# Transformer block: causal multi-head attention followed by a mixed feed-forward network

A Trainium2 kernel in raw Bass, and a series of changes to it. Each change is traced through the code, then its result is given.

The attention part runs five engine programs side by side and orders them only by named semaphores. The tensor engine transposes the weights and inputs in nine groups, then steps through 20 slots per head, issuing score, maximum, value and projection products into PSUM. The scalar engine takes exponentials and high parts, the vector engine takes low parts, row maxima and reciprocals, gpsimd builds masks, forms the low part of the probabilities and adds scaled outputs into `acc`, and the sync engine moves operands by DMA. Double and triple buffers such as `probs`, `probs_h` and `max_ps` are reused behind counts of head, chunk, pair or unit. A feed-forward part with dense, expert and rotation branches then follows in the same style.

## The inputs

The reference program's inputs, by name, type and shape:

~~~text
L0_attn_x: float32 [1, 2048, 128]
L0_attn_Wqkv: float32 [1536, 128]
L0_attn_Wo: float32 [128, 512]
L0_ffn_ln_g: float32 [128]
L0_ffn_ln_b: float32 [128]
L0_ffn_aw1: float32 [128, 512]
L0_ffn_ab1: float32 [512]
L0_ffn_aw2: float32 [512, 128]
L0_ffn_ab2: float32 [128]
L0_ffn_gate_w: float32 [128, 6]
L0_ffn_gate_b: float32 [6]
L0_ffn_ew1: float32 [6, 128, 256]
L0_ffn_eb1: float32 [6, 256]
L0_ffn_ew2: float32 [6, 256, 128]
L0_ffn_eb2: float32 [6, 128]
L0_ffn_gens: float32 [4, 128, 128]
L0_ffn_gc_w: float32 [256, 1]
L0_ffn_gc_b: float32 [1]
~~~

## The kernel

This version passes the check below. Parts that the changes do not touch are left out, as marked.

~~~python
from contextlib import ExitStack
import concourse.bass as bass
from concourse import mybir
F32 = mybir.dt.float32
F32R = mybir.dt.float32r
BF16 = mybir.dt.bfloat16
I32 = mybir.dt.int32
ALU = mybir.AluOpType
ACT = mybir.ActivationFunctionType
AX = mybir.AxisListType
P = 128
T = 2048
E = 128
H = 8
D = 64
CH = 512
NC = T // CH
NT = T // P
TPC = CH // P
NEG = -1e30
LEAD = 22
PAIRS = [2 * (c + 1) for c in range(NC)]
PAIR0 = [sum(PAIRS[:c]) for c in range(NC + 1)]
NP = PAIR0[NC]
UNIT0 = [sum(TPC * (b + 1) for b in range(c)) for c in range(NC + 1)]
NU = UNIT0[NC]
EPS = 1e-5
NA = 4
NX = 6
NXB = 2
NB = NA + NX * NXB
N_SMALL = 9
N_VEC = 5 + NB
NROT = 4
SQUARINGS = 10
HALF = NROT // 2
EARLY = 5
CHOOSE = 12
CHOOSE_TANH = 9
LOGIT_BANK = (5, 7)
EARLY_FEATURES = 3
LAG = 3
RING = 4
NORM_STEPS = (3, 5, 5, 12)
LAYER1 = [P * j if j < NA else 2 * NA * P + P * (j - NA) for j in range(NB)]
LAYER2 = [NA * P + P * j if j < NA else 2 * NA * P + NX * NXB * P + P * (j - NA) for j in range(NB)]
W_COLS = 2 * NB * P
W_PARTS = 8
TURN_AT = {1: 5, 3: 6, 5: 7, 7: 8, 9: 9, 11: 10}
SQUARE_AT = {2: 5, 4: 6, 6: 7, 8: 8, 10: 9}
PRODUCT_AT = {12: 0, 13: 1, 14: 2}
FIRST_TANH_AT = 1
FIRST_WEIGHTS_AT = 3
FEATURES_AT = {0: 2, 2: 3}
LOW_AT = {1: 2, 3: 3}
LOGITS_AT, CHOOSE_AT = 4, 5
CHOOSE_STEPS = (5, 4, 0, 4)
WEIGHTS_AT = {10: 2, 12: 3}
WEIGHTS_LOW_AT = {11: 2, 13: 3}
T_ABEL, T_SPLIT, T_ROTATE, T_NONABEL, T_GATE, T_TANH, T_MIX, T_TURN, T_NORM = 1, 3, 5, 6, 7, 8, 9, 11, 12
def ln_steps(n):
    return 3 * n + 13
# ... lines 63 to 65 left out
    i, offset = g
    return i * (2 * per) + (offset * per + local)
def plus(g, n):
    return (g[0], g[1] + n)
def index(g):
    return g[0] * 2 + g[1]
def wait(eng, sem, value):
    if not isinstance(value, int) or value > 0:
        eng.wait_ge(sem, value)
PROJECT = {0: (0, 1), 6: (1, 1), 10: (2, 1), 16: (3, 1)}
OUTPUT = {5: (3, -1), 7: (0, 0), 12: (1, 0), 19: (2, 0)}
V_HIGH, V_LOW = 15, (16, 18)
DONE = {PAIR0[c + 1] + 2: (c, 0) for c in range(NC)}
def due(table, p, after, h):
    for slot, (c, ahead) in table.items():
        if (slot + after) % NP == p:
            of = h + ahead - (slot + after) // NP
            if 0 <= of < H:
                return [(c, of)]
    return []
def units(p, h):
    for n in (2 * p + LEAD, 2 * p + LEAD + 1):
# ... lines 88 to 96 left out
def bank_beside(table, h, c):
    (slot, ahead), = [(s, a) for s, (of, a) in table.items() if of == c]
    pair = max((h - ahead) * NP + slot - 2, 0)
    return 1 - bank_in_turn(pair // NP, chunk_of(PAIR0, pair % NP))
def q_place(h, c):
    return (c + h % 2 if c == NC - 1 else c) * CH
def attention(nc, acc, ident, pos, qk, v_all, x, w_qkv, w_o, pe2, load_early):
    with ExitStack() as ctx:
        def sb(name, shape, dt=F32):
            return ctx.enter_context(nc.sbuf_tensor(name, shape, dt))
        def psum(name, shape, dt=F32):
            return ctx.enter_context(nc.psum_tensor(name, shape, dt))
        def sem(name):
            return ctx.enter_context(nc.semaphore(name))
# ... lines 111 to 119 left out
        q2 = sb("q2", [P, T + CH], F32R)
        k1 = sb("k1", [P, 2, T], F32R)
        k2 = sb("k2", [P, 2, T], F32R)
        probs = sb("probs", [P, 2, 2, CH])
        probs_h = sb("probs_h", [P, 3, 2, CH], F32R)
        probs_l = sb("probs_l", [P, 2, 2, CH], F32R)
        oh = sb("oh", [P, 2, CH], F32R)
        l_rows = sb("l_rows", [P, 2, CH])
        scaled = sb("scaled", [P, CH])
        m_part = sb("m_part", [P, TPC, NC])
        m_max = sb("m_max", [P, 32])
        m_turn = sb("m_turn", [P, 32])
        l_inv = sb("l_inv", [P, CH // 32])
        ident_b = sb("ident_b", [P, P], BF16)
        mask_kq = sb("mask_kq", [P, 2 * P], BF16)
        wvh, wvl = k1[:, 1, 0:CH], k1[:, 1, CH:2 * CH]
        qk_hi, qk_lo = qk[:, 0, :], qk[:, 1, :]
        sums = slice(D, P)
        x_tok = probs[:].rearrange("p b j q -> p (b j q)").rearrange("p (n e) -> p n e", e=E)
        wq_raw = acc[:, 0:12 * P].rearrange("p (n e) -> p n e", n=12)
        wo_raw = v_all[:, 0, :, :].rearrange("p t d -> p (t d)").rearrange("p (h r d) -> p h r d", h=H, r=2)
        scores = psum("scores", [P, 2, 2, CH])
        max_ps = psum("max_ps", [P, 2, CH])
        out_ps = psum("out_ps", [P, 2, CH])
        def o_ps(h, c):
            return out_ps[:, bank_in_turn(h, c), :]
        def projected_ps(h, c):
            return out_ps[:, bank_beside(PROJECT, h, c), :]
        def output_ps(h, c):
            return out_ps[:, bank_beside(OUTPUT, h, c), :]
        names = """loaded_w_qkv loaded_w_o loaded_x loaded_positions identity_made masks_made ones_beside_v_made
            rows_beside_qk_made sum_cleared maxima_cleared setup_turned setup_high_ready setup_low_ready v_projected
            v_copied v_high_ready v_low_ready qk_projected qk_positioned qk_high_ready qk_low_ready
            max_operands_moved score_operands_moved max_scores_ready tile_max_ready row_max_ready row_max_turned
            max_row_moved scores_ready probs_ready probs_high_ready probs_low_ready pv_done
            head_out_high_ready head_out_low_ready sums_turned sums_inverted inverse_turned
            output_projected output_scaled output_added""".split()
        S = {n: sem(n) for n in names}
        block = ctx.enter_context(nc.Block())
        def group(n, hi):
            if n < 3:
                if n == 2:
                    return wvh if hi else wvl
                return (wth if hi else wtl)[:, 4 * n:4 * (n + 1), :, :].rearrange("p h s d -> p (h s d)")
            if n < 7:
                return (xh if hi else xl)[:, (n - 3) * CH:(n - 2) * CH]
            return (woh if hi else wol)[:, 4 * (n - 7):4 * (n - 6), :].rearrange("p h e -> p (h e)")
        def high(n):
            return group(n, True)
        GROUPS = 3 + 4 + 2
        @block.sync
        def _(sp):
            w_rows = w_qkv.rearrange("(h s d) e -> s d h e", h=H, s=3)
            for s in range(2):
                sp.dma_start(wq_raw[s * D:(s + 1) * D, 0:H, :], w_rows[s]).then_inc(S["loaded_w_qkv"], 16)
            v_rows = w_rows[2].rearrange("d (n r) e -> r d n e", r=2)
            for r in range(2):
                sp.dma_start(wq_raw[r * D:(r + 1) * D, H:H + H // 2, :], v_rows[r]).then_inc(S["loaded_w_qkv"], 16)
            sp.dma_start(x_tok, x.rearrange("b (n p) e -> p (b n) e", p=P)).then_inc(S["loaded_x"], 16)
            for r in range(2):
                sp.dma_start(wo_raw[:, :, r, :], w_o.rearrange("e (h d) -> e h d", d=D)).then_inc(S["loaded_w_o"], 16)
            sp.dma_start(pos[:], pe2).then_inc(S["loaded_positions"], 16)
            def move(out, src, signal):
                sp.dma_start(out.bitcast(F32), src.bitcast(F32)).then_inc(S[signal], 16)
            def section(h):
                for p in range(NP):
                    for c, of in due(PROJECT, p, 1, h):
                        ks = slice(c * CH, (c + 1) * CH)
                        qs = slice(q_place(of, c), q_place(of, c) + CH)
                        if of == 1 and c == 0:
                            sp.wait_ge(S["v_projected"], NT)
                        sp.wait_ge(S["qk_high_ready"], of * NC + c + 1)
                        move(k1[0:D, of % 2, ks], qk_hi[D:P, :], "max_operands_moved")
                        move(k1[D:P, of % 2, ks], qk_hi[D:P, :], "max_operands_moved")
                        if c < NC - 1:
                            wait(sp, S["scores_ready"], (of - 1) * NP + PAIR0[c + 1])
                        else:
                            wait(sp, S["scores_ready"], (of - 2) * NP + PAIR0[c + 1])
                        move(q1[0:D, qs], qk_hi[0:D, :], "max_operands_moved")
                        sp.wait_ge(S["qk_low_ready"], of * NC + c + 1)
                        move(q1[D:P, qs], qk_lo[0:D, :], "max_operands_moved")
                        move(q2[0:D, qs], qk_hi[0:D, :], "score_operands_moved")
                        move(k2[0:D, of % 2, ks], qk_lo[D:P, :], "score_operands_moved")
                    for of, u in units(p, h):
                        c = chunk_of(UNIT0, u)
                        if u + 1 == UNIT0[c + 1]:
                            sp.wait_ge(S["row_max_turned"], of * NC + c + 1)
                            row = q2[D:D + 1, q_place(of, c):q_place(of, c) + CH].rearrange("o (r a j) -> o r a j", r=TPC, a=TPC)
                            for a in range(TPC):
                                move(row[:, :, a, :], m_turn[32 * a:32 * a + TPC, :], "max_row_moved")
            sp.wait_ge(S["rows_beside_qk_made"], 3)
            for h in range(-1, H):
                section(h)
            sp.wait_ge(S["qk_positioned"], H * NC)
            sp.wait_ge(S["max_operands_moved"], 64 * H * NC)
            sp.wait_ge(S["score_operands_moved"], 32 * H * NC)
            sp.wait_ge(S["v_low_ready"], 2 * H)
            load_early(sp)
        @block.gpsimd
        def _(pool):
            pool.memset(ident[:], 0.0).then_inc(S["identity_made"], 1)
            pool.wait_ge(S["identity_made"], 1)
            pool.affine_select(out=ident[:], in_=ident[:], compare_op=ALU.not_equal, fill=1.0, base=0,
                               pattern=[[-1, P]], channel_multiplier=1).then_inc(S["identity_made"], 1)
            pool.memset(ident_b[:], 0.0).then_inc(S["masks_made"], 1)
            pool.memset(mask_kq[:], 0.0).then_inc(S["masks_made"], 1)
            pool.wait_ge(S["masks_made"], 2)
            pool.affine_select(out=ident_b[:], in_=ident_b[:], compare_op=ALU.not_equal, fill=1.0, base=0,
                               pattern=[[-1, P]], channel_multiplier=1).then_inc(S["masks_made"], 1)
            pool.affine_select(out=mask_kq[:], in_=mask_kq[:], compare_op=ALU.is_ge, fill=NEG, base=-P,
                               pattern=[[1, 2 * P]], channel_multiplier=-1).then_inc(S["masks_made"], 1)
            pool.wait_ge(S["masks_made"], 4)
            pool.memset(q2[D:P, :].bitcast(F32), 0.0).then_inc(S["rows_beside_qk_made"], 1)
            pool.memset(k2[D:P, :, :].bitcast(F32), 0.0).then_inc(S["rows_beside_qk_made"], 1)
            pool.wait_ge(S["rows_beside_qk_made"], 2)
            pool.memset(k2[D:D + 1, :, :].bitcast(F32), 1.0).then_inc(S["rows_beside_qk_made"], 1)
            pool.wait_ge(S["rows_beside_qk_made"], 3)
            for b in range(2):
                pool.memset(v1[:, b, :, D:2 * D].bitcast(F32), 1.0).then_inc(S["ones_beside_v_made"], 1)
            pool.wait_ge(S["sum_cleared"], 1)
            def section(h):
                for p in range(NP):
                    if 0 <= h < H:
                        n = h * NP + p
                        c = chunk_of(PAIR0, p)
                        lo = CH // 2 if p == PAIR0[c + 1] - 1 else 0
                        wait(pool, S["probs_high_ready"], n + 1)
                        wait(pool, S["pv_done"], n - 1)
                        pool.tensor_tensor(probs_l[:, p % 2, :, lo:CH], probs[:, p % 2, :, lo:CH],
                                           probs_h[:, n % 3, :, lo:CH], ALU.subtract).then_inc(S["probs_low_ready"], 1)
                    for c, of in due(OUTPUT, p, 0, h):
                        qs = slice(c * CH, (c + 1) * CH)
                        pool.wait_ge(S["output_scaled"], of * NC + c + 1)
                        wait(pool, S["output_added"], of * NC + c)
                        pool.tensor_tensor(acc[:, qs], acc[:, qs], scaled[:], ALU.add).then_inc(S["output_added"], 1)
            for h in range(H + 1):
                section(h)
        @block.scalar
        def _(act):
            for n in range(GROUPS):
                act.wait_ge(S["setup_turned"], n + 1)
                act.activation(high(n), scores[:, n % 4 // 2, n % 2, :], ACT.Copy).then_inc(S["setup_high_ready"], 1)
            def section(h):
                for p in range(NP):
                    for c, of in due(DONE, p, 0, h):
                        act.wait_ge(S["pv_done"], of * NP + PAIR0[c + 1])
                        wait(act, S["output_projected"], of * NC + c - 1)
                        act.activation(oh[0:D, c % 2, :], o_ps(of, c)[0:D, :], ACT.Copy).then_inc(S["head_out_high_ready"], 1)
                    for c, of in due(PROJECT, p, 1, h):
                        n = of * NC + c
                        act.wait_ge(S["qk_positioned"], n + 1)
                        wait(act, S["max_operands_moved"], 64 * n)
                        wait(act, S["score_operands_moved"], 32 * n)
                        act.activation(qk_hi, projected_ps(of, c), ACT.Copy).then_inc(S["qk_high_ready"], 1)
                    if 0 <= h < H:
                        n = h * NP + p
                        c = chunk_of(PAIR0, p)
                        lo = CH // 2 if p == PAIR0[c + 1] - 1 else 0
                        act.wait_ge(S["scores_ready"], n + 1)
                        wait(act, S["probs_low_ready"], n - 1)
                        act.activation(probs[:, p % 2, :, lo:CH], scores[:, p % 2, :, lo:CH], ACT.Exp,
                                       scale=D ** -0.5).then_inc(S["probs_ready"], 1)
                        wait(act, S["pv_done"], n - 2)
                        act.activation(probs_h[:, n % 3, :, lo:CH], scores[:, p % 2, :, lo:CH], ACT.Exp,
                                       scale=D ** -0.5).then_inc(S["probs_high_ready"], 1)
                    if h < 0 and p < NT:
                        act.wait_ge(S["v_projected"], p + 1)
                        act.activation(v_all[:, :, p, :], scores[:, p % 4 // 2, p % 2, :].rearrange("p (h d) -> p h d", h=H),
                                       ACT.Copy).then_inc(S["v_copied"], 1)
                    if p == V_HIGH and 0 <= h + 1 < H:
                        wait(act, S["pv_done"], h * NP)
                        act.wait_ge(S["v_copied"], NT)
                        act.activation(v1[:, (h + 1) % 2, :, 0:D], v_all[:, h + 1, :, :], ACT.Copy).then_inc(S["v_high_ready"], 1)
            for h in range(-1, H + 1):
                section(h)
        @block.vector
        def _(dve):
            for n in range(GROUPS):
                dve.wait_ge(S["setup_high_ready"], n + 1)
                dve.tensor_tensor(group(n, False), scores[:, n % 4 // 2, n % 2, :], high(n), ALU.subtract).then_inc(S["setup_low_ready"], 1)
            dve.memset(acc[:], 0.0).then_inc(S["sum_cleared"], 1)
            dve.memset(m_max[:], 0.0).then_inc(S["maxima_cleared"], 1)
            dve.wait_ge(S["maxima_cleared"], 1)
            def section(h):
                for p in range(NP):
                    for c, of in due(DONE, p, 0, h):
                        n = of * NC + c
                        wait(dve, S["output_scaled"], n - 1)
                        dve.wait_ge(S["pv_done"], of * NP + PAIR0[c + 1])
                        dve.transpose(l_rows[sums, c % 2, :], o_ps(of, c)[sums, :]).then_inc(S["sums_turned"], 1)
                        dve.wait_ge(S["head_out_high_ready"], n + 1)
                        wait(dve, S["output_projected"], n - 1)
                        dve.tensor_tensor(oh[D:P, c % 2, :], o_ps(of, c)[0:D, :], oh[0:D, c % 2, :], ALU.subtract).then_inc(S["head_out_low_ready"], 1)
                    for c, of in due(PROJECT, p, 1, h):
                        n = of * NC + c
                        dve.wait_ge(S["qk_high_ready"], n + 1)
                        wait(dve, S["max_operands_moved"], 64 * n)
                        wait(dve, S["score_operands_moved"], 32 * n)
                        dve.tensor_tensor(qk_lo, projected_ps(of, c), qk_hi, ALU.subtract).then_inc(S["qk_low_ready"], 1)
                    for c, of in due(DONE, p, 1, h):
                        n = of * NC + c
                        dve.wait_ge(S["sums_turned"], n + 1)
                        wait(dve, S["inverse_turned"], n)
                        for rows in (slice(0, D), sums):
                            dve.reciprocal(l_inv[rows, :], l_rows[sums, c % 2, :].rearrange("p (b j) -> p b j", j=32)[:, :, 0]).then_inc(S["sums_inverted"], 1)
                        dve.wait_ge(S["sums_inverted"], 2 * (n + 1))
                        dve.transpose(l_rows[:, c % 2, :].rearrange("p (b j) -> p b j", j=32),
                                      l_inv[:].unsqueeze(2).to_broadcast([P, CH // 32, 32])).then_inc(S["inverse_turned"], 1)
                    for of, u in units(p, h):
                        c, r, j, width = unit_place(u)
                        if u == UNIT0[c]:
                            wait(dve, S["row_max_ready"], of * NC + c)
                        dve.wait_ge(S["max_scores_ready"], of * NU + u + 1)
                        dve.tensor_reduce(m_part[:, r, j:j + 1], max_ps[:, u % 2, 0:width], AX.X, ALU.max).then_inc(S["tile_max_ready"], 1)
                        if u + 1 == UNIT0[c + 1]:
                            n = of * NC + c
                            dve.wait_ge(S["tile_max_ready"], of * NU + u + 1)
                            wait(dve, S["row_max_turned"], n)
                            dve.tensor_reduce(m_max[:, 0:TPC], m_part[:, :, 0:c + 1], AX.X, ALU.max, negate=True).then_inc(S["row_max_ready"], 1)
                            dve.wait_ge(S["row_max_ready"], n + 1)
                            wait(dve, S["max_row_moved"], 64 * n)
                            dve.transpose(m_turn[:], m_max[:]).then_inc(S["row_max_turned"], 1)
                    for c, of in due(OUTPUT, p, 0, h):
                        n = of * NC + c
                        dve.wait_ge(S["output_projected"], n + 1)
                        dve.wait_ge(S["inverse_turned"], n + 1)
                        wait(dve, S["output_added"], n)
                        dve.tensor_tensor(scaled[:], output_ps(of, c), l_rows[:, c % 2, :], ALU.mult).then_inc(S["output_scaled"], 1)
                    for c, of in due(PROJECT, p, 0, h):
                        dve.wait_ge(S["qk_projected"], of * NC + c + 1)
                        dve.tensor_tensor(projected_ps(of, c), projected_ps(of, c), pos[:, c * CH:(c + 1) * CH], ALU.add).then_inc(S["qk_positioned"], 1)
                    if p in V_LOW and 0 <= h + 1 < H:
                        b, part = (h + 1) % 2, V_LOW.index(p)
                        ts = slice(part * NT // 2, (part + 1) * NT // 2)
                        dve.wait_ge(S["v_high_ready"], h + 2)
                        dve.tensor_tensor(v2[:, b, ts, :], v_all[:, h + 1, ts, :], v1[:, b, ts, 0:D], ALU.subtract).then_inc(S["v_low_ready"], 1)
            dve.wait_ge(S["loaded_positions"], 16)
            for h in range(-1, H + 1):
                section(h)
        @block.tensor
        def _(pe):
            pe.wait_ge(S["identity_made"], 2)
            for n in range(GROUPS):
                if n >= 4:
                    pe.wait_ge(S["setup_low_ready"], n - 3)
                if n == 0:
                    pe.wait_ge(S["loaded_w_qkv"], 64)
                if n == 3:
                    pe.wait_ge(S["loaded_x"], 16)
                if n == 7:
                    pe.wait_ge(S["loaded_w_o"], 32)
                for j in range(4):
                    if n < 3:
                        src = wq_raw[:, 4 * n + j, :]
                    elif n < 7:
                        src = x_tok[:, 4 * (n - 3) + j, :]
                    else:
                        src = wo_raw[:, 4 * (n - 7) + j, :, :].rearrange("p r d -> p (r d)")
                    last = pe.transpose(scores[:, n % 4 // 2, n % 2, j * P:(j + 1) * P], src, ident[:])
                last.then_inc(S["setup_turned"], 1)
            def project_v(n):
                if n == 0:
# ... lines 382 to 392 left out
                last.then_inc(S["qk_projected"], 1)
            def maximum(h, u):
                c, r, j, width = unit_place(u)
                if u == UNIT0[c]:
                    pe.wait_ge(S["max_operands_moved"], 64 * (h * NC + c + 1))
                wait(pe, S["tile_max_ready"], h * NU + u - 1)
                n = max(width, 2 * P)
                ks = slice(j * CH, j * CH + n)
                tile = q_place(h, c) + r * P
                last = pe.matmul(max_ps[:, u % 2, 0:n], q1[:, tile:tile + P], k1[:, h % 2, ks], start=True, stop=(j < c))
                if j == c:
                    last = pe.matmul(max_ps[:, u % 2, width - P:width], mask_kq[:, P:2 * P], ident_b[:], start=False, stop=True)
                last.then_inc(S["max_scores_ready"], 1)
            def output(h, c):
                pe.wait_ge(S["head_out_low_ready"], h * NC + c + 1)
                for part, w in enumerate((woh, wol)):
                    last = pe.matmul(output_ps(h, c), w[:, h, :], oh[:, c % 2, :], start=(part == 0), stop=(part == 1))
                last.then_inc(S["output_projected"], 1)
            def score_pair(h, p):
                c = chunk_of(PAIR0, p)
                b = h % 2
                if p == PAIR0[c]:
                    pe.wait_ge(S["max_row_moved"], 64 * (h * NC + c + 1))
                    pe.wait_ge(S["score_operands_moved"], 32 * (h * NC + c + 1))
                wait(pe, S["probs_high_ready"], h * NP + p - 1)
                for j in range(2):
# ... lines 419 to 436 left out
            def pv_pair(h, p):
                n = h * NP + p
                c = chunk_of(PAIR0, p)
                pe.wait_ge(S["probs_low_ready"], n + 1)
                if p == PAIR0[c]:
                    if p == 0:
                        pe.wait_ge(S["v_low_ready"], 2 * (h + 1))
                    take_bank(bank_in_turn(h, c), ("sums_turned", h * NC + c + 1), ("head_out_low_ready", h * NC + c + 1))
                for j in range(2):
                    kb = 2 * (p - PAIR0[c]) + j
                    diag = kb - TPC * c
                    lo = P * min(diag, 2) if diag > 0 else 0
                    hi_v = v1[:, h % 2, kb, :]
                    lo_v = v2[:, h % 2, kb, :]
                    for k, (v, rows, pr) in enumerate(((hi_v, P, probs_h[:, n % 3, j, lo:CH]),
                                                       (lo_v, D, probs_h[:, n % 3, j, lo:CH]),
                                                       (hi_v, P, probs_l[:, p % 2, j, lo:CH]))):
                        last = pe.matmul(o_ps(h, c)[0:rows, lo:CH], v, pr, start=(p == PAIR0[c] and j == 0 and k == 0),
                                         stop=(p == PAIR0[c + 1] - 1 and j == 1 and k == 2))
                last.then_inc(S["pv_done"], 1)
            def section(h):
                for p in range(NP):
                    if 0 <= h < H:
                        score_pair(h, p)
                    for of, u in units(p, h):
                        maximum(of, u)
                    for c, of in due(OUTPUT, p, 0, h):
                        take_bank(bank_beside(OUTPUT, of, c), ("output_scaled", of * NC + c + 1))
                        output(of, c)
                    for c, of in due(PROJECT, p, 0, h):
                        take_bank(bank_beside(PROJECT, of, c), ("qk_low_ready", of * NC + c + 1))
                        project(of, c)
                    if h < 0 and p < NT:
                        project_v(p)
                    if p >= 2 and 0 <= h < H:
                        pv_pair(h, p - 2)
                    if p < 2 and h > 0:
                        pv_pair(h - 1, NP - 2 + p)
            pe.wait_ge(S["masks_made"], 4)
            section(-1)
            pe.wait_ge(S["ones_beside_v_made"], 2)
            pe.wait_ge(S["rows_beside_qk_made"], 3)
            for h in range(H + 1):
                section(h)
def layer_norm(dve, sem, base, src, dst, buf, n):
    stats, mean_var, s, pause = buf
    var, half, guess, t, bits = (s[:, i, 0:n] for i in range(5))
    if not isinstance(base, int) or base > 0:
# ... lines 485 to 495 left out
    dve.wait_ge(sem, base + 2 * n)
    dve.tensor_scalar(var, mean_var[:, 0:n, 1], EPS, None, ALU.add).then_inc(sem, 1)
    yield
    base = base + 2 * n
# ... lines 500 to 502 left out
    dve.wait_ge(sem, base + 2)
    dve.tensor_scalar(guess.bitcast(I32), bits.bitcast(I32), -1, 0x5F3759DF, ALU.mult, ALU.add).then_inc(sem, 1)
    yield
    for k in range(3):
# ... lines 507 to 512 left out
        dve.wait_ge(sem, base + 5 + 3 * k)
        dve.scalar_tensor_tensor(guess, half, 1.5, guess, ALU.add, ALU.mult).then_inc(sem, 1)
        yield
    dve.wait_ge(sem, base + 12)
# ... lines 517 to 520 left out
class Early:
# ... lines 522 to 531 left out
    def load(self, sp, x, ln_g, ln_b, aw1, ab1, aw2, ab2, gate_w, gate_b, ew1, eb1, ew2, eb2, gens, gc_w, gc_b):
        S = self.sems
# ... lines 534 to 545 left out
        A, X = NA * P, NX * NXB * P
# ... lines 547 to 551 left out
def feed_forward(nc, early, acc, ident, eb2, out):
    with ExitStack() as ctx:
        def sb(name, shape, dt=F32):
            return ctx.enter_context(nc.sbuf_tensor(name, shape, dt))
        def sem(name):
            return ctx.enter_context(nc.semaphore(name))
# ... lines 558 to 613 left out
        ps = ctx.enter_context(nc.psum_tensor("ps_ffn", [P, 8, CH], F32))
# ... lines 615 to 626 left out
        S = {n: sem("ffn_" + n) for n in names}
# ... lines 628 to 638 left out
        def _(sp):
# ... lines 640 to 643 left out
            for c in range(NC):
                sp.wait_ge(S["last_norm_steps"], ln_steps(TPC) * (c + 1))
                sp.dma_start(o_v[:, TPC * c:TPC * (c + 1), :], y2[:, TPC * c:TPC * (c + 1), :]).then_inc(S["output_stored"], 16)
            sp.wait_ge(S["output_stored"], 16 * NC)
        PART = W_COLS // W_PARTS
        @block.gpsimd
        def _(pool):
# ... lines 651 to 654 left out
            pool.wait_ge(S["generator_scaled"], 2)
            pool.tensor_tensor(series[:], series[:], half_eye[:].unsqueeze(1).to_broadcast([P, NROT, P]), ALU.add).then_inc(S["series_steps"], 1)
            for h in range(2):
                hs = half(h)
                pool.wait_ge(S["series_steps"], h + 1)
                pool.wait_ge(S["generator_square_taken"], 2 * (h + 1))
                pool.tensor_tensor(series[:, hs, :], series[:, hs, :], e_turn[:, hs, :], ALU.add).then_inc(S["series_steps"], 1)
            pool.tensor_tensor(pick[:], ident[:, 0:NX].unsqueeze(2).to_broadcast([P, NX, P]),
                               ident[:, 32:32 + NX].unsqueeze(2).to_broadcast([P, NX, P]), ALU.add).then_inc(S["pick_made"], 1)
            pool.memset(before[:], 1.0).then_inc(S["before_made"], 1)
            pool.wait_ge(S["before_made"], 1)
            pool.affine_select(out=before[:], in_=before[:], compare_op=ALU.is_gt, fill=0.0, base=0,
                               pattern=[[1, NX], [-1, NX]], channel_multiplier=0).then_inc(S["before_made"], 1)
            for k in range(W_PARTS):
                cols = slice(k * PART, (k + 1) * PART)
                pool.wait_ge(S["weights_high_ready"], k + 1)
                pool.tensor_tensor(w_lo[:, cols], w_raw[:, cols], w_hi[:, cols], ALU.subtract).then_inc(S["weights_low_ready"], 1)
            def section(c, first=False):
                for j in range(NB):
                    if first and j + 1 == min(PRODUCT_AT):
                        pool.wait_ge(S["squared_exponential_taken"], 2 * SQUARINGS)
                        pool.tensor_tensor(e_last[:], e_sum[:, NROT - 1, :], ident[:], ALU.add).then_inc(S["last_exponential_ready"], 1)
                    if j < NA:
                        pool.wait_ge(S["dense_high_ready"], c * NA + (j + 1))
                    else:
                        pool.wait_ge(S["hidden_high_ready"], c * (NB - NA) + (j - NA + 1))
                    wait(pool, S["second_layer_done"], c * NB + (j - RING + 1))
                    r = j % RING
                    pool.tensor_tensor(hid_lo[:, r, :], hid[:, r, :], hid_hi[:, r, :], ALU.subtract).then_inc(S["hidden_low_ready"], 1)
# ... lines 684 to 687 left out
        def _(act):
# ... lines 689 to 742 left out
            def high(c, j):
                r = j % RING
                wait(act, S["second_layer_done"], c * NB + (j - RING + 1))
                act.wait_ge(S["hidden_weighted"], c * (NB - NA) + (j - NA + 1))
                act.activation(hid_hi[:, r, :], hid[:, r, :], ACT.Copy).then_inc(S["hidden_high_ready"], 1)
            def section(c, cur, prev, first=False, second=False):
                for j in range(NB):
                    if cur:
                        bias = ab1_col[:, j:j + 1] if j < NA else eb1_col[:, j - NA:j - NA + 1]
                        act.wait_ge(S["hidden_scores_ready"], c * NB + (j + 1))
                        wait(act, S["hidden_low_ready"], c * NB + (j - RING + 1))
                        act.activation(hid[:, j % RING, :], ps[:, j % 2, :], ACT.Gelu, bias=bias).then_inc(S["hidden_ready"], 1)
                        if j > NA:
                            high(c, j - 1)
                    if first and j == FIRST_TANH_AT:
                        gap_tanh(0)
                    if first and j == FIRST_WEIGHTS_AT:
                        for n in range(2):
                            weights_high(n)
                    if second and j in FEATURES_AT:
                        to_features(FEATURES_AT[j])
                    if second and j == CHOOSE_AT + 2:
                        gap_tanh(1)
                    if second and j in WEIGHTS_AT:
                        weights_high(WEIGHTS_AT[j])
                    if first and j in TURN_AT:
                        turned(TURN_AT[j])
                    if first and j in SQUARE_AT:
                        squared(SQUARE_AT[j])
                    if first and j in PRODUCT_AT:
                        k = PRODUCT_AT[j]
                        act.wait_ge(S["rotation_multiplied"], k + 1)
                        if k < HALF:
                            act.activation(rot[:, k, :], product(0)[:, 0, :], ACT.Copy).then_inc(S["rotation_taken"], 1)
                        else:
                            act.activation(rot_hi[:], product(0)[:, 0, :], ACT.Copy).then_inc(S["rotation_high_ready"], 1)
                    if prev and j == T_ABEL:
                        act.wait_ge(S["second_layer_done"], (c - 1) * NB + NA)
                        wait(act, S["mix_steps"], (c - 1) * 3)
                        act.activation(abel[:], ps[:, 4, :], ACT.Identity, bias=ab2_col).then_inc(S["abel_ready"], 1)
                    if prev and j == T_SPLIT:
                        act.wait_ge(S["moe_summed"], c)
                        wait(act, S["moe_rotated"], c - 1)
                        act.activation(moe_hi[:], ps[:, 5, :], ACT.Copy).then_inc(S["moe_high_ready"], 1)
                    if prev and j == T_NONABEL:
                        act.wait_ge(S["moe_rotated"], c)
                        wait(act, S["gate_summed"], c - 1)
                        wait(act, S["mix_steps"], (c - 1) * 3)
                        act.activation(nonabel[:], ps[:, 6, :], ACT.Copy).then_inc(S["nonabel_ready"], 1)
                    if prev and j == T_TANH:
                        act.wait_ge(S["gate_summed"], c)
                        wait(act, S["mix_steps"], (c - 1) * 3)
                        act.activation(ps[:, 7, :], ps[:, 7, :], ACT.Tanh, scale=0.5, bias=gcb_half[:]).then_inc(S["gate_tanh_ready"], 1)
                if cur:
                    high(c, NB - 1)
# ... lines 798 to 804 left out
        def _(dve):
            dve.memset(eb2_rows[:], 0.0).then_inc(S["eb2_cleared"], 1)
            dve.memset(wt[64:P, :].bitcast(F32), 0.0).then_inc(S["weights_cleared"], 1)
            def residual(c):
                dve.wait_ge(S["attention_turned"], c + 1)
                dve.tensor_tensor(u[:, TPC * c:TPC * (c + 1), :], ps[:, c, :].rearrange("p (t e) -> p t e", e=E),
                                  x_in[:, TPC * c:TPC * (c + 1), :], ALU.add).then_inc(S["residual_ready"], 1)
            def norms(h):
                n = NT // 2
# ... lines 814 to 820 left out
            def add_gate_bias(h):
                n = NT // 2
                dve.wait_ge(S["logits_ready"], 2 * h + 2)
                dve.tensor_tensor(logits[:, tiles(h), :],
                                  ps[:, LOGIT_BANK[h], h * n * NX:(h + 1) * n * NX].rearrange("p (t e) -> p t e", e=NX),
                                  gb.unsqueeze(1).to_broadcast([P, n, NX]), ALU.add).then_inc(S["logits_biased"], 1)
            def choose(h):
                n, ts, base = NT // 2, tiles(h), CHOOSE * h
# ... lines 829 to 841 left out
                dve.wait_ge(S["choice_steps"], base + 3)
                dve.tensor_tensor(gt[:], gt[:], eq[:], ALU.add).then_inc(S["choice_steps"], 1)
                yield
                dve.wait_ge(S["choice_steps"], base + 4)
                dve.tensor_reduce(rank[:], gt[:], AX.X, ALU.add).then_inc(S["choice_steps"], 1)
                yield
                dve.wait_ge(S["choice_steps"], base + 5)
# ... lines 849 to 856 left out
                dve.wait_ge(S["choice_steps"], base + 8)
                dve.tensor_reduce(gap[:, ts], chosen[:], AX.X, ALU.add).then_inc(S["choice_steps"], 1)
                yield
                dve.wait_ge(S["gap_tanh_ready"], h + 1)
                dve.tensor_tensor(mix_w[:], second_first[:], gap_t[:, ts].unsqueeze(2).to_broadcast(part), ALU.mult).then_inc(S["choice_steps"], 1)
                yield
                dve.tensor_scalar(chosen[:], rank[:], 1.5, None, ALU.is_lt).then_inc(S["choice_steps"], 1)
# ... lines 864 to 868 left out
                for col in (0, 32):
                    dve.tensor_scalar(w_pad[:, ts, col:col + NX], mix_w[:], 0.5, None, ALU.mult).then_inc(S["padded_weights_ready"], 1)
                yield
            def weights_low(c):
# ... lines 873 to 896 left out
            dve.tensor_tensor(eb2_lo[:], eb2_rows[:], eb2_hi[:], ALU.subtract).then_inc(S["expert_weights_low_ready"], 1)
            def section(c, cur, prev, first=False, second=False):
                rest, choice = norms(1), choose(1)
                for j in range(NB):
# ... lines 901 to 933 left out
                    if prev and j == T_MIX:
# ... lines 935 to 940 left out
                        dve.wait_ge(S["mix_steps"], base + 1)
                        dve.scalar_tensor_tensor(ps[:, 7, :], ps[:, 7, :], 1.0, delta[:], ALU.add, ALU.mult).then_inc(S["mix_steps"], 1)
                        dve.wait_ge(S["mix_steps"], base + 2)
                        wait(dve, S["mixed_turned"], c - 1)
                        dve.scalar_tensor_tensor(mixed[:], ps[:, 7, :], 0.5, abel[:], ALU.mult, ALU.add).then_inc(S["mix_steps"], 1)
                    if prev and j == T_NORM:
                        dve.wait_ge(S["mixed_turned"], c)
                        ts = bass.ds((c - 1) * TPC, TPC)
                        wait(dve, S["last_norm_steps"], ln_steps(TPC) * (c - 1))
                        dve.scalar_tensor_tensor(last_sum[:], y1[:, ts, :], 2.0, ps[:, 6, :].rearrange("p (t e) -> p t e", e=E),
                                                 ALU.mult, ALU.add).then_inc(S["second_residual_ready"], 1)
                        dve.wait_ge(S["second_residual_ready"], c)
                        norm = layer_norm(dve, S["last_norm_steps"], ln_steps(TPC) * (c - 1), last_sum[:], y2[:, ts, :], ln_buf, TPC)
# ... lines 954 to 962 left out
        def _(pe):
# ... lines 964 to 1045 left out
            def layer2(c, j):
# ... lines 1047 to 1057 left out
                last.then_inc(S["second_layer_done"], 1)
            def section(c, cur, prev, first=False, second=False):
                for j in range(NB):
                    if cur:
# ... lines 1062 to 1066 left out
                        if j >= NA and (j - NA) % NXB == 0:
# ... lines 1068 to 1070 left out
                            wait(pe, S["hidden_weighted"], c * (NB - NA) + NXB * (e - 1))
                            pe.matmul(ps[:, 2 + e % 2, :], pick[:, e, :], chunk(wt, c), start=True, stop=True).then_inc(S["expert_weight_spread"], 1)
                    if first and j == NA + LAG:
                        pe.wait_ge(S["logits_biased"], 1)
# ... lines 1075 to 1091 left out
                    if first and j in PRODUCT_AT:
# ... lines 1093 to 1098 left out
                        pe.matmul(product(0)[:, 0, :], e_turn[:, NROT - 2 - k, :], rot[:, k - 1, :] if k else e_last[:],
                                  start=True, stop=True).then_inc(S["rotation_multiplied"], 1)
                    if prev and j < LAG:
                        layer2(c - 1, NB - LAG + j)
                        if j == LAG - 1:
                            pe.matmul(ps[:, 5, :], eb2_hi[:], chunk(wt, c - 1), start=False, stop=False)
                            pe.matmul(ps[:, 5, :], eb2_lo[:], chunk(wt, c - 1), start=False, stop=True).then_inc(S["moe_summed"], 1)
                    if prev and j == T_ROTATE:
                        pe.wait_ge(S["rotation_low_ready"], 1)
# ... lines 1108 to 1117 left out
                    if prev and j == T_GATE:
                        pe.wait_ge(S["nonabel_ready"], c)
                        pe.matmul(ps[:, 7, :], gc_wide[:, 1, :], nonabel[:], start=False, stop=True).then_inc(S["gate_summed"], 1)
                    if prev and j == T_TURN:
                        pe.wait_ge(S["mix_steps"], 3 * c)
# ... lines 1123 to 1138 left out
def transformer_block(nc, x, w_qkv, w_o, ln_g, ln_b, aw1, ab1, aw2, ab2, gate_w, gate_b, ew1, eb1, ew2, eb2,
                      gens, gc_w, gc_b, pe2, out):
    ffn_arrays = (x, ln_g, ln_b, aw1, ab1, aw2, ab2, gate_w, gate_b, ew1, eb1, ew2, eb2, gens, gc_w, gc_b)
    with ExitStack() as ctx:
        def sb(name, shape, dt=F32):
            return ctx.enter_context(nc.sbuf_tensor(name, shape, dt))
# ... lines 1145 to 1149 left out
        loaded = {name: ctx.enter_context(nc.semaphore(name)) for name in ("early_x_loaded", "early_generators_loaded",
# ... lines 1151 to 1154 left out
_INS = ["L0_attn_x", "L0_attn_Wqkv", "L0_attn_Wo", "L0_ffn_ln_g", "L0_ffn_ln_b", "L0_ffn_aw1", "L0_ffn_ab1",
# ... lines 1156 to 1164 left out
def kernel(**inputs):
# ... lines 1166 to 1171 left out
    args = [nc.dram_tensor(name, a.shape, F32, kind="ExternalInput").ap() for name, a in arrays.items()]
    args.append(nc.dram_tensor("out", (1, T, E), F32, kind="ExternalOutput").ap())
# ... lines 1174 to 1177 left out
~~~

## The check

Each version is built for the chip and then run in the instruction-level simulator with its race detector on. The run must end, and the outputs must be finite and agree with the reference within bounds. A version can fail by a data race (a PSUM bank conflict among them), a semaphore race, a deadlock, NaN or inf, wrong values, a read of memory that it has not written, or a refusal by the build. The simulator fills memory that was never written with NaN and refuses most reads of bytes that still belong to an earlier tile.

## Change 1, to the kernel above

~~~diff
--- before.py
+++ after.py
@@ -236,6 +236,8 @@
             pool.wait_ge(S["rows_beside_qk_made"], 3)
             for b in range(2):
                 pool.memset(v1[:, b, :, D:2 * D].bitcast(F32), 1.0).then_inc(S["ones_beside_v_made"], 1)
+            pool.wait_ge(S["setup_turned"], 3)
+            pool.memset(acc[:], 0.0).then_inc(S["sum_cleared"], 1)
             pool.wait_ge(S["sum_cleared"], 1)
             def section(h):
                 for p in range(NP):
~~~

The change adds, on gpsimd, a wait for `setup_turned` at 3 and a second memset of `acc` that also increments `sum_cleared`, beside the vector engine's existing memset. Two things are to be checked: whether the two memsets of `acc` are ordered against each other, and whether `sum_cleared` at 1 means that every clearing of `acc` has finished before the first accumulation into it.

The new `pool.memset(acc[:], 0.0)` on gpsimd waits for `setup_turned` at 3, which the tensor engine raises after three transposed groups. The existing `dve.memset(acc[:], 0.0)` follows nine waits on `setup_high_ready`. Both write the whole of `acc`. Before its memset, the vector engine waits for nothing that gpsimd raises at or after the new one; through the tensor engine it inherits only `identity_made` at 2, which lies earlier in gpsimd's program. Before the new memset, gpsimd in turn waits for nothing that the vector memset or a later vector instruction raises. No line orders the two writes of `acc`, so they race.

`sum_cleared` now receives two increments, while `pool.wait_ge(S["sum_cleared"], 1)` asks for one. Either memset ends the wait, so a count of 1 does not show that both are finished. The pair of writes is likely met first.

Both memsets store 0.0, and `output_scaled` comes from a vector instruction queued behind the vector memset, so a chip would still find zeros. The rule broken is the race detector's.

Verdict: it fails with a data race.

Result: the version failed with a data race.

~~~text
RaceCondition: Single-core race (core 0)
WRITE(acc) without proper synchronization with prior op WRITE(acc) which is Pool instruction #17, but this WRITE is only synchronized with Pool instructions through #7.
Prior Instruction I-549 :  PL Memset wait:S[setup_turned]>=3 out=[dt.float32@acc_set:[[2048, 128], [1, 2048]]] mode=Const constant=0  update:S[sum_cleared]++1
Current Instruction I-2233 : DVE Memset out=[dt.float32@acc_set:[[2048, 128], [1, 2048]]] mode=Const constant=0  update:S[sum_cleared]++1
~~~

## Change 2, to the kernel above

This one passes the check and is taken as given; a later change starts from it.

~~~diff
--- before.py
+++ after.py
@@ -72,9 +72,10 @@
 def wait(eng, sem, value):
     if not isinstance(value, int) or value > 0:
         eng.wait_ge(sem, value)
-PROJECT = {0: (0, 1), 6: (1, 1), 10: (2, 1), 16: (3, 1)}
+PROJECT = {0: (0, 1), 6: (1, 1), 11: (2, 1), 16: (3, 1)}
 OUTPUT = {5: (3, -1), 7: (0, 0), 12: (1, 0), 19: (2, 0)}
 V_HIGH, V_LOW = 15, (16, 18)
+INVERT = {3: (3, -1), 5: (0, 0), 10: (1, 0), 16: (2, 0)}
 DONE = {PAIR0[c + 1] + 2: (c, 0) for c in range(NC)}
 def due(table, p, after, h):
     for slot, (c, ahead) in table.items():
@@ -126,7 +127,9 @@
         oh = sb("oh", [P, 2, CH], F32R)
         l_rows = sb("l_rows", [P, 2, CH])
         scaled = sb("scaled", [P, CH])
-        m_part = sb("m_part", [P, TPC, NC])
+        m_part = sb("m_part", [P, TPC, NC + 1])
+        m_diag = sb("m_diag", [P, TPC, P])
+        mask_qk = sb("mask_qk", [P, P])
         m_max = sb("m_max", [P, 32])
         m_turn = sb("m_turn", [P, 32])
         l_inv = sb("l_inv", [P, CH // 32])
@@ -150,7 +153,7 @@
         names = """loaded_w_qkv loaded_w_o loaded_x loaded_positions identity_made masks_made ones_beside_v_made
             rows_beside_qk_made sum_cleared maxima_cleared setup_turned setup_high_ready setup_low_ready v_projected
             v_copied v_high_ready v_low_ready qk_projected qk_positioned qk_high_ready qk_low_ready
-            max_operands_moved score_operands_moved max_scores_ready tile_max_ready row_max_ready row_max_turned
+            max_operands_moved score_operands_moved max_scores_ready tile_max_ready diagonal_max_ready row_max_ready row_max_turned
             max_row_moved scores_ready probs_ready probs_high_ready probs_low_ready pv_done
             head_out_high_ready head_out_low_ready sums_turned sums_inverted inverse_turned
             output_projected output_scaled output_added""".split()
@@ -223,12 +226,15 @@
                                pattern=[[-1, P]], channel_multiplier=1).then_inc(S["identity_made"], 1)
             pool.memset(ident_b[:], 0.0).then_inc(S["masks_made"], 1)
             pool.memset(mask_kq[:], 0.0).then_inc(S["masks_made"], 1)
-            pool.wait_ge(S["masks_made"], 2)
+            pool.memset(mask_qk[:], 0.0).then_inc(S["masks_made"], 1)
+            pool.wait_ge(S["masks_made"], 3)
+            pool.affine_select(out=mask_qk[:], in_=mask_qk[:], compare_op=ALU.is_ge, fill=NEG, base=0,
+                               pattern=[[-1, P]], channel_multiplier=1).then_inc(S["masks_made"], 1)
             pool.affine_select(out=ident_b[:], in_=ident_b[:], compare_op=ALU.not_equal, fill=1.0, base=0,
                                pattern=[[-1, P]], channel_multiplier=1).then_inc(S["masks_made"], 1)
             pool.affine_select(out=mask_kq[:], in_=mask_kq[:], compare_op=ALU.is_ge, fill=NEG, base=-P,
                                pattern=[[1, 2 * P]], channel_multiplier=-1).then_inc(S["masks_made"], 1)
-            pool.wait_ge(S["masks_made"], 4)
+            pool.wait_ge(S["masks_made"], 6)
             pool.memset(q2[D:P, :].bitcast(F32), 0.0).then_inc(S["rows_beside_qk_made"], 1)
             pool.memset(k2[D:P, :, :].bitcast(F32), 0.0).then_inc(S["rows_beside_qk_made"], 1)
             pool.wait_ge(S["rows_beside_qk_made"], 2)
@@ -299,7 +305,9 @@
                 dve.tensor_tensor(group(n, False), scores[:, n % 4 // 2, n % 2, :], high(n), ALU.subtract).then_inc(S["setup_low_ready"], 1)
             dve.memset(acc[:], 0.0).then_inc(S["sum_cleared"], 1)
             dve.memset(m_max[:], 0.0).then_inc(S["maxima_cleared"], 1)
-            dve.wait_ge(S["maxima_cleared"], 1)
+            dve.memset(m_part[:], NEG).then_inc(S["maxima_cleared"], 1)
+            dve.wait_ge(S["maxima_cleared"], 2)
+            dve.wait_ge(S["masks_made"], 6)
             def section(h):
                 for p in range(NP):
                     for c, of in due(DONE, p, 0, h):
@@ -316,7 +324,7 @@
                         wait(dve, S["max_operands_moved"], 64 * n)
                         wait(dve, S["score_operands_moved"], 32 * n)
                         dve.tensor_tensor(qk_lo, projected_ps(of, c), qk_hi, ALU.subtract).then_inc(S["qk_low_ready"], 1)
-                    for c, of in due(DONE, p, 1, h):
+                    for c, of in due(INVERT, p, 0, h):
                         n = of * NC + c
                         dve.wait_ge(S["sums_turned"], n + 1)
                         wait(dve, S["inverse_turned"], n)
@@ -330,12 +338,20 @@
                         if u == UNIT0[c]:
                             wait(dve, S["row_max_ready"], of * NC + c)
                         dve.wait_ge(S["max_scores_ready"], of * NU + u + 1)
-                        dve.tensor_reduce(m_part[:, r, j:j + 1], max_ps[:, u % 2, 0:width], AX.X, ALU.max).then_inc(S["tile_max_ready"], 1)
+                        if j < c:
+                            dve.tensor_reduce(m_part[:, r, 2 + j:3 + j], max_ps[:, u % 2, :], AX.X, ALU.max).then_inc(S["tile_max_ready"], 1)
+                        elif r == 0:
+                            dve.tensor_tensor(m_diag[:, r, :], max_ps[:, u % 2, 0:P], mask_qk[:], ALU.add).then_inc(S["tile_max_ready"], 1)
+                        else:
+                            dve.tensor_tensor(m_diag[:, r, :], max_ps[:, u % 2, width - P:width], mask_qk[:], ALU.add)
+                            dve.tensor_reduce(m_part[:, r, 1:2], max_ps[:, u % 2, 0:width - P], AX.X, ALU.max).then_inc(S["tile_max_ready"], 1)
                         if u + 1 == UNIT0[c + 1]:
                             n = of * NC + c
                             dve.wait_ge(S["tile_max_ready"], of * NU + u + 1)
+                            dve.tensor_reduce(m_part[:, :, 0], m_diag[:], AX.X, ALU.max).then_inc(S["diagonal_max_ready"], 1)
+                            dve.wait_ge(S["diagonal_max_ready"], n + 1)
                             wait(dve, S["row_max_turned"], n)
-                            dve.tensor_reduce(m_max[:, 0:TPC], m_part[:, :, 0:c + 1], AX.X, ALU.max, negate=True).then_inc(S["row_max_ready"], 1)
+                            dve.tensor_reduce(m_max[:, 0:TPC], m_part[:, :, 0:c + 2], AX.X, ALU.max, negate=True).then_inc(S["row_max_ready"], 1)
                             dve.wait_ge(S["row_max_ready"], n + 1)
                             wait(dve, S["max_row_moved"], 64 * n)
                             dve.transpose(m_turn[:], m_max[:]).then_inc(S["row_max_turned"], 1)
~~~

## Change 3, on top of change 2

~~~diff
--- before.py
+++ after.py
@@ -338,20 +338,12 @@
                         if u == UNIT0[c]:
                             wait(dve, S["row_max_ready"], of * NC + c)
                         dve.wait_ge(S["max_scores_ready"], of * NU + u + 1)
-                        if j < c:
-                            dve.tensor_reduce(m_part[:, r, 2 + j:3 + j], max_ps[:, u % 2, :], AX.X, ALU.max).then_inc(S["tile_max_ready"], 1)
-                        elif r == 0:
-                            dve.tensor_tensor(m_diag[:, r, :], max_ps[:, u % 2, 0:P], mask_qk[:], ALU.add).then_inc(S["tile_max_ready"], 1)
-                        else:
-                            dve.tensor_tensor(m_diag[:, r, :], max_ps[:, u % 2, width - P:width], mask_qk[:], ALU.add)
-                            dve.tensor_reduce(m_part[:, r, 1:2], max_ps[:, u % 2, 0:width - P], AX.X, ALU.max).then_inc(S["tile_max_ready"], 1)
+                        dve.tensor_reduce(m_part[:, r, j:j + 1], max_ps[:, u % 2, 0:width], AX.X, ALU.max).then_inc(S["tile_max_ready"], 1)
                         if u + 1 == UNIT0[c + 1]:
                             n = of * NC + c
                             dve.wait_ge(S["tile_max_ready"], of * NU + u + 1)
-                            dve.tensor_reduce(m_part[:, :, 0], m_diag[:], AX.X, ALU.max).then_inc(S["diagonal_max_ready"], 1)
-                            dve.wait_ge(S["diagonal_max_ready"], n + 1)
                             wait(dve, S["row_max_turned"], n)
-                            dve.tensor_reduce(m_max[:, 0:TPC], m_part[:, :, 0:c + 2], AX.X, ALU.max, negate=True).then_inc(S["row_max_ready"], 1)
+                            dve.tensor_reduce(m_max[:, 0:TPC], m_part[:, :, 0:c + 1], AX.X, ALU.max, negate=True).then_inc(S["row_max_ready"], 1)
                             dve.wait_ge(S["row_max_ready"], n + 1)
                             wait(dve, S["max_row_moved"], 64 * n)
                             dve.transpose(m_turn[:], m_max[:]).then_inc(S["row_max_turned"], 1)
@@ -415,9 +407,7 @@
                 n = max(width, 2 * P)
                 ks = slice(j * CH, j * CH + n)
                 tile = q_place(h, c) + r * P
-                last = pe.matmul(max_ps[:, u % 2, 0:n], q1[:, tile:tile + P], k1[:, h % 2, ks], start=True, stop=(j < c))
-                if j == c:
-                    last = pe.matmul(max_ps[:, u % 2, width - P:width], mask_kq[:, P:2 * P], ident_b[:], start=False, stop=True)
+                last = pe.matmul(max_ps[:, u % 2, 0:n], q1[:, tile:tile + P], k1[:, h % 2, ks], start=True, stop=True)
                 last.then_inc(S["max_scores_ready"], 1)
             def output(h, c):
                 pe.wait_ge(S["head_out_low_ready"], h * NC + c + 1)
@@ -488,7 +478,7 @@
                         pv_pair(h, p - 2)
                     if p < 2 and h > 0:
                         pv_pair(h - 1, NP - 2 + p)
-            pe.wait_ge(S["masks_made"], 4)
+            pe.wait_ge(S["masks_made"], 6)
             section(-1)
             pe.wait_ge(S["ones_beside_v_made"], 2)
             pe.wait_ge(S["rows_beside_qk_made"], 3)
~~~

The change drops the causal mask from the row maximum on both engines, reduces each score tile straight into `m_part`, and raises the tensor engine's `masks_made` wait to 6. Two things are to be checked: whether a shift taken over unmasked diagonal scores keeps the exponentials and their sums in range, and whether `m_part[:, :, 0:c + 1]` holds only the current chunk's maxima when `m_max` is formed.

The row maximum reaches the scores as a shift: `m_max` is negated, turned, and moved into row `D` of `q2`, beside the ones in row `D` of `k2`. The unmasked reduction over `0:width` covers every visible key and adds later keys of the same 128-key block. The shift is thus at least the visible maximum, and visible exponents stay at or below zero, apart from rounding and the low part of the keys, which `maximum` leaves out. It is the same for all keys of a query, so it cancels against the sum. A sum would vanish only if a later key exceeded every visible one by about 8 × 87, near 700 raw units, which is over 10 in each of 64 products. The diff does not touch `score_pair`, so whatever masks the scores that are exponentiated stays as it was.

A chunk has `TPC * (c + 1)` units, four rows `r` by columns `j` from 0 to `c`, and each writes `m_part[:, r, j:j + 1]`. The first unit waits for `row_max_ready` at `of * NC + c`, so the previous reduction is over. The final one waits for `tile_max_ready` at `of * NU + u + 1`, so all columns `0:c + 1` are new.

`m_diag` has no reader left, and three memsets plus three selects supply the tensor engine's 6.

Verdict: it passes the check.

Result: the version passed the check.

## Change 4, to the kernel above

~~~diff
--- before.py
+++ after.py
@@ -147,7 +147,8 @@
             return out_ps[:, bank_beside(PROJECT, h, c), :]
         def output_ps(h, c):
             return out_ps[:, bank_beside(OUTPUT, h, c), :]
-        names = """loaded_w_qkv loaded_w_o loaded_x loaded_positions identity_made masks_made ones_beside_v_made
+        names = """loaded_turned_0 loaded_turned_1 loaded_turned_2 loaded_turned_3 loaded_turned_4 loaded_turned_5
+            loaded_turned_6 loaded_w_o loaded_positions identity_made masks_made ones_beside_v_made
             rows_beside_qk_made sum_cleared maxima_cleared setup_turned setup_high_ready setup_low_ready v_projected
             v_copied v_high_ready v_low_ready qk_projected qk_positioned qk_high_ready qk_low_ready
             max_operands_moved score_operands_moved max_scores_ready tile_max_ready row_max_ready row_max_turned
@@ -170,12 +171,17 @@
         @block.sync
         def _(sp):
             w_rows = w_qkv.rearrange("(h s d) e -> s d h e", h=H, s=3)
-            for s in range(2):
-                sp.dma_start(wq_raw[s * D:(s + 1) * D, 0:H, :], w_rows[s]).then_inc(S["loaded_w_qkv"], 16)
+            for n in range(2):
+                hs = slice(n * H // 2, (n + 1) * H // 2)
+                for s in range(2):
+                    sp.dma_start(wq_raw[s * D:(s + 1) * D, hs, :], w_rows[s][:, hs, :]).then_inc(S[f"loaded_turned_{n}"], 16)
             v_rows = w_rows[2].rearrange("d (n r) e -> r d n e", r=2)
             for r in range(2):
-                sp.dma_start(wq_raw[r * D:(r + 1) * D, H:H + H // 2, :], v_rows[r]).then_inc(S["loaded_w_qkv"], 16)
-            sp.dma_start(x_tok, x.rearrange("b (n p) e -> p (b n) e", p=P)).then_inc(S["loaded_x"], 16)
+                sp.dma_start(wq_raw[r * D:(r + 1) * D, H:H + H // 2, :], v_rows[r]).then_inc(S["loaded_turned_2"], 16)
+            x_rows = x.rearrange("b (n p) e -> p (b n) e", p=P)
+            for c in range(NC):
+                ts = slice(TPC * c, TPC * (c + 1))
+                sp.dma_start(x_tok[:, ts, :], x_rows[:, ts, :]).then_inc(S[f"loaded_turned_{3 + c}"], 16)
             for r in range(2):
                 sp.dma_start(wo_raw[:, :, r, :], w_o.rearrange("e (h d) -> e h d", d=D)).then_inc(S["loaded_w_o"], 16)
             sp.dma_start(pos[:], pe2).then_inc(S["loaded_positions"], 16)
@@ -236,6 +242,8 @@
             pool.wait_ge(S["rows_beside_qk_made"], 3)
             for b in range(2):
                 pool.memset(v1[:, b, :, D:2 * D].bitcast(F32), 1.0).then_inc(S["ones_beside_v_made"], 1)
+            pool.wait_ge(S["setup_turned"], 3)
+            pool.memset(acc[:], 0.0).then_inc(S["sum_cleared"], 1)
             pool.wait_ge(S["sum_cleared"], 1)
             def section(h):
                 for p in range(NP):
@@ -297,7 +305,6 @@
             for n in range(GROUPS):
                 dve.wait_ge(S["setup_high_ready"], n + 1)
                 dve.tensor_tensor(group(n, False), scores[:, n % 4 // 2, n % 2, :], high(n), ALU.subtract).then_inc(S["setup_low_ready"], 1)
-            dve.memset(acc[:], 0.0).then_inc(S["sum_cleared"], 1)
             dve.memset(m_max[:], 0.0).then_inc(S["maxima_cleared"], 1)
             dve.wait_ge(S["maxima_cleared"], 1)
             def section(h):
@@ -362,10 +369,8 @@
             for n in range(GROUPS):
                 if n >= 4:
                     pe.wait_ge(S["setup_low_ready"], n - 3)
-                if n == 0:
-                    pe.wait_ge(S["loaded_w_qkv"], 64)
-                if n == 3:
-                    pe.wait_ge(S["loaded_x"], 16)
+                if n < 7:
+                    pe.wait_ge(S[f"loaded_turned_{n}"], 32 if n < 3 else 16)
                 if n == 7:
                     pe.wait_ge(S["loaded_w_o"], 32)
                 for j in range(4):
~~~

The change splits the weight and input loads over one semaphore per transposed group, and moves the clearing of `acc` from the vector engine to gpsimd behind `setup_turned` at 3. Two things are to be checked: whether `setup_turned` at 3 means that every read of `wq_raw` is over before the memset, and whether each `loaded_turned` count covers all bytes its group's transposes read.

`wq_raw` is `acc[:, 0:12 * P]`, and its slots are read by groups 0 to 2 as `wq_raw[:, 4 * n + j, :]`, 12 slots in all. Groups 3 to 6 read `x_tok` in `probs`; groups 7 and 8 read `wo_raw` in `v_all`. The last transpose of each group raises `setup_turned`. The Trainium skill's page "TensorE: Matmul & The Clock Gate" states that matmuls complete in program order, so a count of 3 means that all 12 reads are over. The loads into those slots landed before the transposes. The memset raises `sum_cleared` to 1, and gpsimd waits for it before `section`. Groups 0 to 2 need no `setup_low_ready`, so no circle arises.

Group 0 reads heads 0 to 3 and group 1 heads 4 to 7, each loaded by two DMAs of 16, matching the wait for 32. Group 2 reads slots 8 to 11, also two DMAs. Group `3 + c` reads `x_tok` tiles `4c` to `4c + 3`, one DMA, matching 16. Each wait equals its semaphore's total, and the page "DMA: Bandwidth & Descriptors" makes the full count the sign of landed data.

Verdict: it passes the check.

Result: the version passed the check.
